# A change to a kernel

A Trainium2 kernel in raw Bass. Each change is traced through the code before it is run; then its result is given, and at the end why.

## The inputs

From the reference program:

~~~python
kernel_name = 'mk_perceiver_d2_seqx_r8_4eccc6'
~~~

The reference program's inputs, by name, type and shape:

~~~text
x: float32 [8, 32, 256]
ctx_2048: float32 [8, 512, 256]
mask_BxS2_bk0: bool [8, 512]
L0_attn_norm_w: float32 [256]
L0_attn_norm_b: float32 [256]
L0_attn_x_proj_w: float32 [256, 256]
L0_attn_dt_proj_w: float32 [256, 128]
L0_attn_dt_proj_b: float32 [256]
L0_attn_A_log: float32 [256, 64]
L0_attn_D_param: float32 [256]
L0_attn_out_proj_w: float32 [256, 256]
L0_ffn_gate_w: float32 [256, 64]
L0_ffn_bias: float32 [64]
L0_ffn_w_gate: float32 [64, 256, 96]
L0_ffn_w_up: float32 [64, 256, 96]
L0_ffn_w_down: float32 [64, 96, 256]
L0_ffn_ws_gate: float32 [256, 96]
L0_ffn_ws_up: float32 [256, 96]
L0_ffn_ws_down: float32 [96, 256]
L1_xattn_Wq: float32 [256, 256]
L1_xattn_bq: float32 [256]
L1_xattn_Wkv: float32 [256, 512]
L1_xattn_bkv: float32 [512]
L1_xattn_Wp: float32 [256, 256]
L1_xattn_bp: float32 [256]
L1_attn_W_in: float32 [1024, 256]
L1_attn_conv_w: float32 [512, 1, 4]
L1_attn_conv_b: float32 [512]
L1_attn_W_out: float32 [256, 512]
L1_attn_W_mlp1: float32 [1024, 256]
L1_attn_W_mlp2: float32 [256, 1024]
L1_ffn_gate_weight: float32 [16, 256]
L1_ffn_w_gate: float32 [16, 256, 176]
L1_ffn_w_up: float32 [16, 256, 176]
L1_ffn_w_down: float32 [16, 176, 256]
L1_ffn_ws_gate: float32 [256, 352]
L1_ffn_ws_up: float32 [256, 352]
L1_ffn_ws_down: float32 [352, 256]
~~~

## The kernel

This version passes the check below. Parts that the changes do not touch are left out, as marked.

~~~python
import concourse.bass as bass
from concourse import mybir
from contextlib import ExitStack
F32 = mybir.dt.float32
BF16 = mybir.dt.bfloat16
F16 = mybir.dt.float16
I32 = mybir.dt.int32
ALU = mybir.AluOpType
ACT = mybir.ActivationFunctionType
AX = mybir.AxisListType
ds = bass.ds
P = 128
B, L, D = 8, 32, 256
T = B * L
TC = T // P
KC = D // P
S = 512
NK = B * S
NKC = NK // P
LN_EPS = 1e-5
NEG = 1e30
ROUND = 12582912.0
# ... lines 23 to 37 left out
H, HD = 16, 16
# ... lines 39 to 43 left out
        self.eng, self.sem, self.n = eng, sem, 0
# ... lines 45 to 58 left out
    def vector(self, dve, step, out, in_, done=None, each=None):
# ... lines 60 to 86 left out
def transpose_tokens(nc, psum_bank, src, ident):
    out = psum_bank.rearrange("p (k t) -> p k t", k=KC)
    for t in range(TC):
        for k in range(KC):
            last = nc.tensor.transpose(out[:, k, t * P:(t + 1) * P], src[:, t, k * P:(k + 1) * P], ident[:, :])
    return last
def keep_warm(nc, g, bank, count, width=4):
    moving = g["onesb"][:, :].unsqueeze(1).to_broadcast([P, width, P])
    for _ in range(count):
        nc.tensor.matmul(bank[:, 0:width * P].rearrange("p (a b) -> p a b", a=width), g["identb"][:, :], moving,
                         start=True, stop=True)
def scope(nc):
    ctx = ExitStack()
    def sb(name, shape, dt=F32):
        return ctx.enter_context(nc.sbuf_tensor(name, shape, dt))
    def banks(name):
        return ctx.enter_context(nc.psum_tensor(name, [P, 8, 512], F32))
    def sem(name):
        return ctx.enter_context(nc.semaphore(name))
# ... lines 106 to 108 left out
    g["ident"] = sb("ident", [P, P])
# ... lines 110 to 112 left out
    g["before"] = sb("before_bf16", [P, P], BF16)
# ... lines 114 to 121 left out
def xattn0_stage(nc, d, g):
    ctx, sb, banks, sem = scope(nc)
    x, ident, identb = g["x"], g["ident"], g["identb"]
    with ctx:
# ... lines 126 to 139 left out
        ps = banks("a_psum")
# ... lines 141 to 157 left out
        with nc.Block() as block:
            @block.sync
            def _(sp):
                sp.dma_start(x[:, :, :], d["x"].rearrange("(t p) c -> p t c", p=P)).then_inc(g["x_in"], 16)
                sp.dma_start(mask_i[:, :, :], d["mask"]).then_inc(mask_in, 16)
                for t in range(TC):
                    half = slice(t * NK // TC, (t + 1) * NK // TC)
                    sp.dma_start(ctxT[:, :, half], d["ctxT"][:, :, half]).then_inc(ctxT_in[t], 16)
                for t in range(TC):
                    half = slice(t * NKC // TC, (t + 1) * NKC // TC)
# ... lines 168 to 172 left out
            def _(pool):
# ... lines 174 to 185 left out
            def _(dve):
# ... lines 187 to 208 left out
            def _(act):
# ... lines 210 to 222 left out
            def _(pe):
# ... lines 224 to 250 left out
def scan_stage(nc, d, g):
    ctx, sb, banks, sem = scope(nc)
    x, ident = g["x"], g["ident"]
    DCH = D // P
    NT = 4
    TILES = N // NT
    UN = 4
    EDGES = (0, 2 * NT, N // 2, 13 * NT, N)
    with ctx:
# ... lines 260 to 262 left out
        cols = sb("b_cols", [P, 4, DCH])
        A = sb("b_A", [P, DCH, N])
# ... lines 265 to 281 left out
        ps = banks("b_psum")
# ... lines 283 to 285 left out
        w_in = sem("b_w_in")
# ... lines 287 to 317 left out
        out_psum = sem("b_out_psum")
# ... lines 319 to 337 left out
        with nc.Block() as block:
            @block.sync
            def _(sp):
# ... lines 341 to 345 left out
                src = d["c_scratch"].rearrange("(g n) t -> g (n t)", n=NT)
                for q in range(4):
                    part = slice(q * TILES // 4, (q + 1) * TILES // 4)
# ... lines 349 to 351 left out
            def _(pool):
# ... lines 353 to 370 left out
            def _(dve):
# ... lines 372 to 443 left out
            def _(act):
# ... lines 445 to 451 left out
                for k in range(DCH):
                    astep(nc.scalar.activation(sp_l[:, k, :], ps[:, 4, k * T:(k + 1) * T], ACT.Abs,
                                               bias=cols[:, 2, k:k + 1]))
# ... lines 455 to 460 left out
                for t in range(TC):
                    with act.Fori(EDGES[3], EDGES[4]) as n:
                        nc.scalar.activation(bdiag[t][:, ds(n, 1), :], ident[:, :].unsqueeze(1), ACT.Copy,
                                             scale=bc[:, t, ds(n, 1)]).then_inc(act_diag_ready, 1)
                act.wait_ge(dt_ready, 1)
                act.wait_ge(edges_ready, 2)
                def decay(c, n, m, s, more):
                    act.wait_ge(h_ready, m + (UN - 1))
                    out = dA[s % 2][:, :].rearrange("p (t n b l) -> p t n b l", t=TC, n=NT, l=L)
                    src = dtT[:, c, :].rearrange("p (t b l) -> p t b l", t=TC, l=L)[:, :, :, 1:L]
                    for j in range(NT):
                        nc.scalar.activation(out[:, :, j, :, 1:L], src, ACT.Exp,
                                             scale=A[:, c, ds(n * NT + j, 1)]).then_inc(dA_ready, 1)
                tiles_of(act, decay)
            @block.tensor
            def _(pe):
# ... lines 477 to 479 left out
                transpose_tokens(nc, ps[:, 1, :], z, ident).then_inc(zT_psum, 1)
                keep_warm(nc, g, ps[:, 7, :], 13)
                pe.wait_ge(znT_ready, 1)
                pe.wait_ge(w_in, 80)
# ... lines 484 to 552 left out
                last.then_inc(out_psum, 1)
class Moe:
# ... lines 555 to 557 left out
    def parts(self, w, width):
# ... lines 559 to 585 left out
PAIRS = GRP // 2
# ... lines 587 to 624 left out
def moe0_stage(nc, d, g):
    ctx, sb, banks, sem = scope(nc)
    x, ident = g["x"], g["ident"]
    XT, GU, AT, ST, OUT, ACC = range(6)
    with ctx:
# ... lines 630 to 642 left out
        back = [sb(f"c_back{s}", [P, PAIRS, T]) for s in range(3)]
# ... lines 644 to 657 left out
        r.bias = sb("c_bias", [P, E0])
# ... lines 659 to 665 left out
        ps = banks("c_psum")
# ... lines 667 to 671 left out
        out_psum = ps[:, OUT, :].rearrange("p (q c) -> p q c", q=PAIRS)
# ... lines 673 to 710 left out
        with nc.Block() as block:
            @block.sync
            def _(sp):
                sp.dma_start(gate_w[:, :, :], d["gatec"]).then_inc(small_in, 16)
                sp.dma_start(r.bias[:, :], d["bias0"]).then_inc(small_in, 16)
# ... lines 716 to 721 left out
            def _(pool):
# ... lines 723 to 731 left out
                nc.gpsimd.tensor_tensor(xr[:, :, :], xn[:, :, :], xp[0][:, :, :], ALU.subtract).then_inc(rest_ready, 1)
                pool.wait_ge(part_ready, 2)
                pool.wait_ge(rest_ready, 1)
                nc.gpsimd.tensor_tensor(xp[2][:, :, :], xr[:, :, :], xp[1][:, :, :], ALU.subtract).then_inc(part_ready, 1)
# ... lines 736 to 746 left out
            def _(dve):
# ... lines 748 to 758 left out
                nc.vector.tensor_tensor(r.pos[:, :, :], r.pos[:, :, :], count_psum, ALU.add).then_inc(pos_ready, 1)
# ... lines 760 to 776 left out
                def keep_back(grp):
# ... lines 778 to 780 left out
                    nc.vector.tensor_copy(back[grp % 3][:, :, :], st_psum).then_inc(back_ready, 1)
                def keep_out(grp):
# ... lines 783 to 785 left out
                    nc.vector.tensor_copy(out[grp % 2][:, :, :], out_psum).then_inc(out_ready, 1)
# ... lines 787 to 800 left out
            def _(act):
                ln.scalar(act)
                act.wait_ge(xnT_done, 1)
                nc.scalar.activation(xnT[:, :, :], ps[:, OUT, :].rearrange("p (k t) -> p k t", k=KC),
                                     ACT.Copy).then_inc(xnT_ready, 1)
                act.wait_ge(xn_ready, 1)
                nc.scalar.activation(xp[0][:, :, :], xn[:, :, :], ACT.Copy).then_inc(part_ready, 1)
# ... lines 808 to 815 left out
                nc.scalar.activation(xp[1][:, :, :], xr[:, :, :], ACT.Copy).then_inc(part_ready, 1)
                act.wait_ge(shared_aT_done, 1)
                nc.scalar.activation(shared_aT[:, :, :], at_psum, ACT.Copy).then_inc(shared_aT_ready, 1)
                act.wait_ge(pads_ready, 6)
                def keep_gathered(grp):
# ... lines 821 to 823 left out
                    nc.scalar.activation(xT[grp % 2][:, :, 0:SLOTS], xt_psum, ACT.Copy).then_inc(xT_ready, 1)
# ... lines 825 to 829 left out
                def keep_aT(grp):
# ... lines 831 to 833 left out
                    nc.scalar.activation(aT[grp % 2][:, :, :], at_psum, ACT.Copy).then_inc(aT_ready, 1)
# ... lines 835 to 842 left out
            def _(pe):
# ... lines 844 to 848 left out
                transpose_tokens(nc, ps[:, OUT, :], xn, ident).then_inc(xnT_done, 1)
# ... lines 850 to 878 left out
                    last = nc.tensor.matmul(count_psum[:, t, :], g["before"][:, :], r.selb[:, t, :], start=(t == 0), stop=True)
# ... lines 880 to 958 left out
def moe_stage(nc, d, g, moe):
    ctx, sb, banks, sem = scope(nc)
    x, ident = g["x"], g["ident"]
    nm = moe.name
# ... lines 963 to 966 left out
    with ctx:
# ... lines 968 to 986 left out
        ps = banks(nm + "_psum")
# ... lines 988 to 1020 left out
        with nc.Block() as block:
            @block.sync
            def _(sp):
                sp.dma_start(gate_w[:, :, :], d[f"gate{nm}"]).then_inc(small_in, 16)
            @block.gpsimd
            def _(pool):
                nc.gpsimd.memset(r.ext[:, :, experts:], NEG).then_inc(pads_ready, 1)
            @block.vector
            def _(dve):
# ... lines 1030 to 1054 left out
            def _(act):
                ln.scalar(act)
                act.wait_ge(xnT_psum, 1)
                nc.scalar.activation(xnT[:, :, :], ps[:, 6, :].rearrange("p (k t) -> p k t", k=KC),
                                     ACT.Copy).then_inc(xnT_ready, 1)
                act.preload_act_table(ACT.Exp)
                act.wait_ge(max_ready, 1)
                nc.scalar.activation(r.scores[:, :, :], r.logit[:, :, :], ACT.Exp).then_inc(score_ready, 1)
# ... lines 1063 to 1082 left out
                def half(grp, s, t, q, i, end):
# ... lines 1084 to 1089 left out
            def _(pe):
                keep_warm(nc, g, ps[:, 7, :], 17)
                pe.wait_ge(xn_ready, 1)
                transpose_tokens(nc, ps[:, 6, :], xn, ident).then_inc(xnT_psum, 1)
# ... lines 1094 to 1132 left out
                def half(grp, s, t, q, i, end):
# ... lines 1134 to 1137 left out
                half_steps(pe, half)
K_PARTS = 3
KPS = 2
def layer1_memory(nc, d, g, sb, sem):
    g["v"] = sb("v", [P, NKC, D])
    g["vam"] = sb("v_absmax", [P, D])
    g["qs"] = sb("qs", [P, TC, H, 100], BF16)
    g["kT_stored"] = [sem(f"kT_stored{s}") for s in range(2)]
    g["w_inT"] = sb("w_inT", [P, KC, 2 * INNER])
    g["w_inT_in"] = sem("w_inT_in")
def layer1_experts(nc, d, g, sb, sem):
# ... lines 1149 to 1155 stand in the diff
    axes = [P, TC * H, HD]
    step(nc.vector.tensor_reduce(absmax, f3, AX.X, ALU.max, apply_absolute_value=True))
    step(nc.vector.tensor_scalar(s, absmax, 1.0 / 127.0, 1e-8, ALU.mult, ALU.max))
    step(nc.vector.reciprocal(rs, s))
    step(nc.vector.tensor_tensor(i3, f3, rs.unsqueeze(2).to_broadcast(axes), ALU.mult))
# ... lines 1161 to 1168 stand in the diff
        return columns(part)[0]
    p0 = part_to(q3, 0)
    step(nc.vector.tensor_tensor(r3, q3, p0, ALU.subtract))
    p1 = part_to(r3, 1)
    step(nc.vector.tensor_tensor(q3, r3, p1, ALU.subtract))
    nc.vector.tensor_copy(columns(2)[0], q3).then_inc(done, 1)
def kv_stage(nc, d, g):
    ctx, sb, banks, sem = scope(nc)
    x, ident, identb = g["x"], g["ident"], g["identb"]
    STEPS = NKC // KPS
    KEYS = KPS * P
    with ctx:
# ... lines 1181 to 1191 left out
        parts = [sb(f"k_parts{s}", [P, K_PARTS, KPS, D], BF16) for s in range(2)]
# ... lines 1193 to 1204 left out
        ps = banks("k_psum")
# ... lines 1206 to 1211 left out
        w_in = sem("k_w_in")
# ... lines 1213 to 1241 left out
        with nc.Block() as block:
            @block.sync
            def _(sp):
                sp.dma_start(bkv[:, :], d["bkv"]).then_inc(bias_in, 16)
                for dst, name in ((wq, "wq"), (bq, "bq"), (wkv, "wkv")):
                    sp.dma_start(dst[:], d[name]).then_inc(w_in, 16)
# ... lines 1248 to 1258 left out
            def _(dve):
# ... lines 1260 to 1263 left out
                dve.wait_ge(w_in, 48)
# ... lines 1265 to 1275 left out
                def quantize_keys(m, s, i, more):
# ... lines 1277 to 1286 left out
                    nc.vector.tensor_tensor(i4, k4, rs4.unsqueeze(3).to_broadcast([P, KPS, H, HD]), ALU.mult).then_inc(k_read, 1)
# ... lines 1288 to 1290 left out
                    nc.vector.tensor_tensor(kq[s][:, :, :].rearrange("p c (h e) -> p (c h) e", e=HD), i3,
                                            sc[:, :].unsqueeze(2).to_broadcast([P, KPS * H, HD]), ALU.mult).then_inc(kq_ready, 1)
                    if isinstance(m, int) and m == STEPS - 1:
# ... lines 1294 to 1296 left out
                        nc.vector.tensor_tensor(rest[s][:, :, :], kq[s][:, :, :], parts[s][:, 0],
                                                ALU.subtract).then_inc(rest_ready, 1)
# ... lines 1299 to 1301 left out
                        nc.vector.tensor_tensor(parts[s][:, 2], rest[s][:, :, :], parts[s][:, 1],
                                                ALU.subtract).then_inc(part2_ready, 1)
# ... lines 1304 to 1313 left out
            def _(pool):
                nc.gpsimd.memset(bias_rows[:, :], 0.0).then_inc(bias_ready, 1)
                pool.wait_ge(bias_in, 16)
                for q in range(K_PARTS - 1):
                    pool.wait_ge(bias_ready, 2 + 2 * q)
                    nc.gpsimd.tensor_tensor(bias_rest[q][:, :], ([bkv] + bias_rest)[q][:, :], bias_part[q][:, :],
                                            ALU.subtract).then_inc(bias_ready, 1)
                pool.sem_inc(rest_ready, 2)
                def split(m, s, i, more):
# ... lines 1323 to 1325 left out
                    nc.gpsimd.tensor_tensor(rest[s][:, :, :], kq[s][:, :, :], parts[s][:, 0], ALU.subtract).then_inc(rest_ready, 1)
                    pool.wait_ge(part1_ready, m + 1)
                    nc.gpsimd.tensor_tensor(parts[s][:, 2], rest[s][:, :, :], parts[s][:, 1], ALU.subtract).then_inc(part2_ready, 1)
                all_steps(pool, split)
            @block.scalar
            def _(act):
# ... lines 1332 to 1334 left out
                nc.scalar.activation(bias_part[0][:, :], bkv[:, :], ACT.Copy).then_inc(bias_ready, 1)
                for q in range(1, K_PARTS):
                    act.wait_ge(bias_ready, 1 + 2 * q)
                    nc.scalar.activation(bias_part[q][:, :], bias_rest[q - 1][:, :], ACT.Copy).then_inc(bias_ready, 1)
                    if q == 1:
                        act.wait_ge(xnT_psum, 1)
                        nc.scalar.activation(xnT[:, :, :], ps[:, 4, :].rearrange("p (k t) -> p k t", k=KC),
                                             ACT.Copy).then_inc(xnT_ready, 1)
                act.wait_ge(bias_ready, 2 * K_PARTS)
                for q in range(K_PARTS):
                    row = slice(32 * q, 32 * q + 1)
                    nc.scalar.activation(bias_rows[row, :], bias_part[q][row, :], ACT.Copy).then_inc(bias_ready, 1)
# ... lines 1347 to 1349 left out
                def copy_values(m, s):
                    act.wait_ge(kv_psum, m + 1)
                    nc.scalar.activation(v[:, ds(m * KPS, KPS), :], psum_kv(s, 1), ACT.Copy).then_inc(v_read, 1)
                def copy_turned(m, s, i):
                    act.wait_ge(kT_psum, m + 3)
                    act.wait_ge(kT_stored[s], i * 16 + 16)
                    nc.scalar.activation(kT[s][:, :, :], psT[s], ACT.Copy).then_inc(kT_ready, 1)
# ... lines 1357 to 1359 left out
                def split(m, s, i, more):
                    act.wait_ge(kq_ready, m + 1)
                    act.wait_ge(kT_psum, m + 1)
                    nc.scalar.activation(parts[s][:, 0], kq[s][:, :, :], ACT.Copy).then_inc(part0_ready, 1)
# ... lines 1364 to 1370 left out
                    nc.scalar.activation(parts[s][:, 1], rest[s][:, :, :], ACT.Copy).then_inc(part1_ready, 1)
# ... lines 1372 to 1380 left out
            def _(pe):
# ... lines 1382 to 1384 left out
                transpose_tokens(nc, ps[:, 4, :], xn, ident).then_inc(xnT_psum, 1)
                pe.wait_ge(xnT_ready, 1)
                pe.wait_ge(w_in, 48)
# ... lines 1388 to 1392 left out
                def project(m, s, i):
                    pe.wait_ge(cT_in[s], i * 16 + 16)
                    pe.wait_ge(k_read, m + 1)
                    pe.wait_ge(v_read, m + 1)
                    for part in range(2):
                        cols = slice(part * D, (part + 1) * D)
                        for j in range(KPS):
                            for k in range(KC):
                                nc.tensor.matmul(psum_kv(s, part)[:, j, :], cT[s][:, k, j * P:(j + 1) * P], wkv[:, k, cols],
                                                 start=(k == 0), stop=False)
                            last = nc.tensor.matmul(psum_kv(s, part)[:, j, :], g["onesb"][0:K_PARTS * 32, :],
                                                    bias_rows[:, cols], start=False, stop=True)
                    last.then_inc(kv_psum, 1)
                def turn(m, s, i, more):
                    if more:
                        project(m + 2, s, i + 1)
                    else:
                        pe.wait_ge(k_read, STEPS + 1)
                        keep_warm(nc, g, ps[:, 0, :], 12 if s == 0 else 6)
                    pe.wait_ge(part2_ready, m + 1)
                    pe.wait_ge(kT_ready, m + 1)
                    for q in range(K_PARTS):
                        for k in range(KC):
                            for j in range(KPS):
                                last = nc.tensor.transpose(psT[s][:, q * KC + k, j * P:(j + 1) * P],
                                                           parts[s][:, q, j, k * P:(k + 1) * P], identb[:, :])
                    last.then_inc(kT_psum, 1)
                pe.wait_ge(bias_ready, 3 * K_PARTS)
                for s in range(2):
                    project(s, s, 0)
                all_steps(pe, turn)
LOG255 = 5.541263545158426
HALF_ULP_ONE = 1024.0
def xattn1_stage(nc, d, g):
    ctx, sb, banks, sem = scope(nc)
    x, ident, identb = g["x"], g["ident"], g["identb"]
    QT = 4
    QUARTER = NK // QT
# ... lines 1431 to 1437 stand in the diff
    ODD = tuple(j for j in BY_PE if j % 2 == 1)
    RING = tuple(j for j in BY_PE if j < 2) + ("values",) + tuple(j for j in BY_PE if j >= 2)
    TURN_BANK = 6
    with ctx:
        wp = sb("d_wp", [P, KC, D])
        bp = sb("d_bp", [P, D])
        spent = g["w0_early"][:, :, :].rearrange("p s f -> p (s f)")
        qs = g["qs"]
        qT = sb("d_qT", [P, H, T], BF16)
        kst = [sb(f"d_kst{s}", [QROWS, NK], BF16) for s in range(2)]
        ident16 = sb("d_ident_f16", [P, P], F16)
        nm = sb("d_nmax", [P, TC, H, QT])
        zp = sb("d_zpart", [P, TC, H, QT])
        mb = sb("d_mm_log255", [P, TC, H, QT])
        log255 = sb("d_log255", [P, QT])
        rz = sb("d_rz", [P, TC, H])
        dm = sb("d_dm", [P, TC, H, QT])
        lift = [sb(f"d_lift{t}", [P, QT]) for t in range(TC)]
        e = [sb(f"d_e{j}", [P, QUARTER])[:, :] for j in range(4)] \
            + [spent[:, j * QUARTER:(j + 1) * QUARTER] for j in range(4)]
        r = [sb(f"d_rounded{t}", [P, NK], F16) for t in range(TC)]
        pT = [sb(f"d_probsT{s}", [P, TC, NKC, P], F16) for s in range(2)]
        unlift = sb("d_minus_1024", [P, P], F16)
# ... lines 1461 to 1469 stand in the diff
        flatb = flat.bitcast(BF16)
        chain = sem("d_dve_chain")
        w_in = sem("d_w_in")
        k_in = [sem(f"d_k_in{s}") for s in range(2)]
        ident_ready = sem("d_ident_ready")
        qT_psum = sem("d_qT_psum")
        qTa_ready = sem("d_qTa_ready")
        qTv_ready = sem("d_qTv_ready")
        scores_ready = sem("d_scores_ready")
        nm_ready = sem("d_nm_ready")
        mb_ready = sem("d_mb_ready")
        e_ready = sem("d_e_ready")
        lift_ready = sem("d_lift_ready")
        r_ready = sem("d_r_ready")
        turn_psum = sem("d_turn_psum")
        turned_in = [sem(f"d_turned_in{t}") for t in range(TC)]
        even_copied = sem("d_even_copied")
        odd_copied = sem("d_odd_copied")
# ... lines 1488 to 1499 stand in the diff
        def rounds(body):
            for m in range(H + 2):
                body(m)
        def quarter(m, j):
            slot = (m * APH + j) % 3
            return flat[:, slot * QUARTER:(slot + 1) * QUARTER]
        def turn_bank(m, use):
# ... lines 1507 to 1509 left out
        def head_cols(h):
            return slice(h * HD, (h + 1) * HD)
        def tile_of(a, j):
            t, f = j // QT, j % QT
            return a[t][:, f * QUARTER:(f + 1) * QUARTER]
        with nc.Block() as block:
            @block.sync
            def _(sp):
                for s in range(2):
# ... lines 1519 to 1526 stand in the diff
                    sp.dma_start(dst[:], d[name]).then_inc(w_in, 16)
                sp.dma_start(g["w_inT"][:, :, :], d["w_inT"]).then_inc(g["w_inT_in"], 16)
                def turn_unit(m, t):
                    sp.wait_ge(r_ready, m * APH + (t + 1) * QT)
                    if m >= 2:
                        sp.wait_ge(av_done, m + 1)
                    sp.dma_start_transpose(pT[m % 2][:, t, :, :], r[t][:, :]).then_inc(turned_in[t], 16)
                for m in range(H):
                    if 0 in BY_DMA:
                        turn_unit(m, 0)
                    if m + 2 < H:
                        sp.wait_ge(scores_ready, m * APH + APH)
                        load_keys((m + 2) * HD, m % 2)
                    if 1 in BY_DMA:
                        turn_unit(m, 1)
            @block.gpsimd
# ... lines 1543 to 1559 stand in the diff
                            pool.wait_ge(turn_psum, (m - 1) * len(BY_PE) + BY_PE.index(j) + 1)
                        elif m >= 1 and f == 0:
                            pool.wait_ge(turned_in[t], m * 16)
                        nc.gpsimd.tensor_scalar(tile_of(r, j), e[j], lift[t][:, f:f + 1], HALF_ULP_ONE, ALU.mult,
                                                ALU.add).then_inc(r_ready, 1)
                for m in range(H):
                    round_head(m, m % 2)
            @block.vector
            def _(dve):
                step = Steps(dve, chain)
                nc.vector.tensor_copy(ident16[:, :], identb[:, :]).then_inc(ident_ready, 1)
                step(nc.vector.memset(log255[:, 0:QT - 1], 0.0))
                step(nc.vector.memset(log255[:, QT - 1:QT], LOG255))
                for b in (1, 3):
                    dve.wait_ge(qT_psum, b + 1)
                    nc.vector.tensor_copy(qT[0:QROWS, b * HPB:(b + 1) * HPB, :],
                                          flatb[0:QROWS, b * HPB * T:(b + 1) * HPB * T]
                                          .rearrange("p (h t) -> p h t", h=HPB)).then_inc(qTv_ready, 1)
                def value_scale():
                    dve.wait_ge(vall_ready, 1)
                    step(nc.vector.tensor_scalar(sv[:, :], vall[:, :], 1.0 / 127.0, 1e-8, ALU.mult, ALU.max))
                    nc.vector.reciprocal(rsv[:, :], sv[:, :]).then_inc(rsv_ready, 1)
                def search(m, j):
                    t, f = j // QT, j % QT
                    dve.wait_ge(scores_ready, m * APH + (j + 1))
                    nc.vector.tensor_reduce(nm[:, t, m:m + 1, f:f + 1], quarter(m, j).unsqueeze(1), AX.X, ALU.max,
                                            negate=True).then_inc(nm_ready, 1)
                    if f == QT - 1:
                        dve.wait_ge(nm_ready, m * APH + (j + 1))
                        nc.vector.tensor_tensor_scan(mb[:, t, m, :], nm[:, t, m, :], log255[:, :], NEG, ALU.min,
                                                     ALU.add).then_inc(mb_ready, 1)
                def copy_even(m, j):
                    t, f = j // QT, j % QT
                    dve.wait_ge(turn_psum, m * len(BY_PE) + (BY_PE.index(j) + 1 - len(BY_PE)))
                    if 3 <= m < H + 2:
                        dve.wait_ge(av_done, m)
                    nc.vector.tensor_scalar(pT[1 - m % 2][:, t, f * CPQ:(f + 1) * CPQ, :].rearrange("p c q -> p (c q)"),
                                            turn_tile(m, j), -HALF_ULP_ONE, None, ALU.add).then_inc(even_copied, 1)
                def finish(m):
# ... lines 1599 to 1640 stand in the diff
                for b in (0, 2):
                    act.wait_ge(qT_psum, b + 1)
                    nc.scalar.activation(qT[0:QROWS, b * HPB:(b + 1) * HPB, :],
                                         flatb[0:QROWS, b * HPB * T:(b + 1) * HPB * T]
                                         .rearrange("p (h t) -> p h t", h=HPB), ACT.Copy).then_inc(qTa_ready, 1)
                def exps(m, j):
                    t, f = j // QT, j % QT
                    act.wait_ge(nm_ready, m * APH + (j + 1))
                    if 1 <= m < H:
                        act.wait_ge(r_ready, m * APH + (j + 1 - APH))
                    nc.scalar.activation(e[j].unsqueeze(1), quarter(m, j).unsqueeze(1), ACT.Exp, bias=nm[:, t, m:m + 1, f],
                                         accum_out=zp[:, t, m:m + 1, f]).then_inc(e_ready, 1)
                    if f == QT - 1:
                        act.wait_ge(mb_ready, m * TC + (t + 1))
                        nc.scalar.activation(lift[t][:, :].unsqueeze(1), nm[:, t, m:m + 1, :], ACT.Exp, scale=-1.0,
                                             bias=mb[:, t, m:m + 1, QT - 1]).then_inc(lift_ready, 1)
                def copy_odd(m, j):
                    t, f = j // QT, j % QT
                    act.wait_ge(turn_psum, m * len(BY_PE) + (BY_PE.index(j) + 1 - len(BY_PE)))
                    if 3 <= m < H + 2:
# ... lines 1661 to 1678 stand in the diff
                    for t in range(TC):
                        q = hd * TC + t
                        last = nc.tensor.transpose(flatb[0:QROWS, q * P:(q + 1) * P], qs[:, t, hd, 0:QROWS], identb[:, :])
                    if hd % HPB == HPB - 1:
                        last.then_inc(qT_psum, 1)
                pe.sem_inc(av_done, 2)
                pe.wait_ge(qTa_ready, 2)
                pe.wait_ge(qTv_ready, 2)
                pe.wait_ge(ident_ready, 2)
                def scores(m, j):
                    t, f = j // QT, j % QT
                    if j == 0:
                        pe.wait_ge(k_in[m % 2], (m // 2 + 1) * LOADED)
                    if 1 <= m < H or j >= 3:
                        pe.wait_ge(e_ready, m * APH + (j - 2))
                    for b in range(QUARTER // 512):
                        at = f * QUARTER + b * 512
                        last = nc.tensor.matmul(quarter(m, j)[:, b * 512:(b + 1) * 512], qT[0:QROWS, m:m + 1, t * P:(t + 1) * P],
                                                kst[m % 2][0:QROWS, at:at + 512], start=True, stop=True)
                    last.then_inc(scores_ready, 1)
                def bank_free(m, use):
                    at = m * len(RING) + RING.index(use) - 2
                    while at >= 0:
                        back, before = at // len(RING), RING[at % len(RING)]
                        if before == "values" and back >= 2:
                            pe.wait_ge(o_ready, back - 1)
                            return
                        if before != "values" and 1 <= back <= H:
                            copied, some = ((even_copied, EVEN), (odd_copied, ODD))[before % 2]
                            pe.wait_ge(copied, (back - 1) * len(some) + some.index(before) + 1)
# ... lines 1709 to 1715 stand in the diff
                                                   ident16[:, :])
                    last.then_inc(turn_psum, 1)
                def values(m, t):
                    out = ps[:, turn_bank(m, "values"), t * HD:(t + 1) * HD]
                    if t == 0:
                        bank_free(m, "values")
                        pe.wait_ge(vh_ready, m - 1)
# ... lines 1723 to 1727 left out
                    for b in range(NKC):
                        last = nc.tensor.matmul(out, pT[m % 2][:, t, b, :], vh[m % 2][:, b, :], start=(b == 0),
                                                stop=(b == NKC - 1 and t not in BY_DMA))
                        if t in BY_DMA:
                            last = nc.tensor.matmul(out, unlift[:, :], vh[m % 2][:, b, :], start=False, stop=(b == NKC - 1))
                    if t == TC - 1:
                        last.then_inc(av_done, 1)
                def tensor_head(m):
                    for j in range(APH):
                        if m < H:
                            scores(m, j)
                        if j == 2 and 2 <= m < H + 2:
                            values(m, 1)
# ... lines 1741 to 1758 stand in the diff
    step(nc.vector.reciprocal(ss[:, :, 1], ss[:, :, 1]))
    step(nc.vector.tensor_scalar(ss[:, :, 1], ss[:, :, 1], D ** 0.5, None, ALU.mult))
    nc.vector.tensor_tensor(out[:, :, :], in_[:, :, :], ss[:, :, 1:2].to_broadcast([P, TC, D]), ALU.mult).then_inc(done, 1)
def conv_stage(nc, d, g):
    ctx, sb, banks, sem = scope(nc)
    x, ident = g["x"], g["ident"]
    EC = INNER // P
    MC = MLP // P
    with ctx:
        w_in = g["w_inT"]
# ... lines 1769 to 1784 left out
        ps = banks("e_psum")
# ... lines 1786 to 1799 left out
        out_psum = sem("e_out_psum")
# ... lines 1801 to 1805 left out
        with nc.Block() as block:
            @block.sync
            def _(sp):
# ... lines 1809 to 1814 left out
            def _(dve):
# ... lines 1816 to 1823 left out
                for c in range(EC):
# ... lines 1825 to 1828 left out
                    src = xz(c).rearrange("p (b l) -> p b l", l=L)
# ... lines 1830 to 1839 left out
                dve.wait_ge(out_psum, 1)
                for t in range(TC):
                    nc.vector.tensor_tensor(y1[:, t, :], y[:, t, :], ps[:, 4 + t, 0:D], ALU.add).then_inc(y_ready, 1)
# ... lines 1843 to 1851 left out
            def _(act):
# ... lines 1853 to 1858 left out
                def copy_hT(dst, count):
                    act.wait_ge(hT_psum, count)
                    nc.scalar.activation(dst[:, :, :], ps[:, 6 + count - 1, :].rearrange("p (k t) -> p k t", k=KC),
                                         ACT.Copy).then_inc(hT_ready, 1)
# ... lines 1863 to 1877 left out
            def _(pe):
                keep_warm(nc, g, ps[:, 5, :], 28)
                pe.wait_ge(hn_ready, 1)
                transpose_tokens(nc, ps[:, 6, :], hn, ident).then_inc(hT_psum, 1)
# ... lines 1882 to 1897 left out
                last.then_inc(out_psum, 1)
                keep_warm(nc, g, ps[:, 6, :], 12)
                pe.wait_ge(hn_ready, 2)
                transpose_tokens(nc, ps[:, 7, :], hn, ident).then_inc(hT_psum, 1)
# ... lines 1902 to 1915 left out
def store_stage(nc, d, g):
    ctx, sb, banks, sem = scope(nc)
    with ctx:
        out_done = sem("out_done")
        with nc.Block() as block:
            @block.sync
            def _(sp):
# ... lines 1923 to 1925 left out
    ctx, sb, banks, sem = scope(nc)
# ... lines 1927 to 1939 left out
def kernel(**inputs):
# ... lines 1941 to 1943 left out
    def rows(a):
# ... lines 1945 to 2008 left out
    d["c_scratch"] = nc.dram_tensor("c_scratch", (N, T), F32).ap()
# ... lines 2010 to 2013 left out
~~~

## The check

Each version is built for the chip and then run in the instruction-level simulator with its race detector on. The run must end, and the outputs must be finite and agree with the reference within bounds. A version can fail by a data race, a semaphore race, a deadlock, NaN or inf, wrong values, a read of memory that it has not written, or a refusal by the build. The simulator fills memory that was never written with NaN and refuses most reads of bytes that still belong to an earlier tile.

## Change 1, to the kernel above

~~~diff
--- before.py
+++ after.py
@@ -1149,7 +1149,8 @@
     g["w1"] = sb("w1", [P, NG1, SLOT1])
     g["shared1"] = sb("shared1", [P, SLOT1])
     g["w1_in"] = sem("w1_in")
-PRODUCTS = ((0, 0), (0, 1), (0, 2), (1, 0), (1, 1), (2, 0))
+PRODUCTS = ((0, 0), (1, 0), (2, 0), (0, 1), (1, 1), (0, 2))
+KEY_RUNS = ((0, 0, 3), (1, 3, 5), (2, 5, 6))
 QROWS = len(PRODUCTS) * HD
 def quantize_queries(nc, step, src, scaled, out, rest, s, rs, absmax, qs, done):
     f3, i3, q3, r3 = (a[:, :, :].rearrange("p t (h e) -> p (t h) e", e=HD) for a in (src, scaled, out, rest))
@@ -1161,8 +1162,11 @@
     step(nc.vector.tensor_scalar(i3, i3, ROUND, ROUND, ALU.add, ALU.subtract))
     step(nc.vector.tensor_tensor(q3, i3, s.unsqueeze(2).to_broadcast(axes), ALU.mult))
     def columns(part):
-        by_row = qs[:, :, :, 0:QROWS].rearrange("p t h (e j) -> p (t h) e j", j=len(PRODUCTS))
-        return [by_row[:, :, :, j] for j, (pq, _) in enumerate(PRODUCTS) if pq == part]
+        found = []
+        for _, lo, hi in KEY_RUNS:
+            run = qs[:, :, :, lo * HD:hi * HD].rearrange("p t h (e j) -> p (t h) e j", j=hi - lo)
+            found += [run[:, :, :, j - lo] for j in range(lo, hi) if PRODUCTS[j][0] == part]
+        return found
     def part_to(src_, part):
         for c in columns(part):
             step(nc.vector.tensor_copy(c, src_))
@@ -1431,7 +1435,7 @@
     CPQ = QUARTER // P
     APH = TC * QT
     HPB = 4
-    LOADED = 16 * len(PRODUCTS)
+    LOADED = 16 * len(KEY_RUNS)
     BY_DMA = (0,)
     BY_PE = tuple(j for j in range(APH) if j // QT not in BY_DMA)
     EVEN = tuple(j for j in BY_PE if j % 2 == 0)
@@ -1461,9 +1465,10 @@
         vall = sb("d_v_absmax", [P, D])
         sv = sb("d_v_scale", [P, D])
         rsv = sb("d_v_rscale", [P, D])
-        vhf = [sb(f"d_vh_scaled{s}", [P, NKC, HD]) for s in range(2)]
+        vhi = sb("d_vh_scaled", [P, NKC, HD])
         vh = [sb(f"d_vh{s}", [P, NKC, HD], F16) for s in range(2)]
         o = sb("d_o", [P, TC, D])
+        back = sb("d_back_scale", [P, TC, D])
         oT = sb("d_oT", [P, KC, T])
         ps = banks("d_psum")
         flat = ps[:, :, :].rearrange("p a b -> p (a b)")
@@ -1488,12 +1493,15 @@
         av_done = sem("d_av_done")
         vall_ready = sem("d_vall_ready")
         rsv_ready = sem("d_rsv_ready")
-        vhf_ready = sem("d_vhf_ready")
+        vhi_ready = sem("d_vhi_ready")
         vh_ready = sem("d_vh_ready")
         o_ready = sem("d_o_ready")
         dm_ready = sem("d_dm_ready")
         de_ready = sem("d_de_ready")
+        z_ready = sem("d_z_ready")
         o_scaled = sem("d_o_scaled")
+        r_vector = sem("d_r_vector")
+        r_scalar = sem("d_r_scalar")
         oT_psum = sem("d_oT_psum")
         oT_ready = sem("d_oT_ready")
         out_psum = sem("d_out_psum")
@@ -1519,8 +1527,9 @@
                     sp.wait_ge(g["kT_stored"][s], 16 * (NKC // KPS // 2 + 1))
                 parts = d["kT_scratch"].rearrange("(q c) n -> q c n", q=K_PARTS)
                 def load_keys(row, s):
-                    for j, (_, pk) in enumerate(PRODUCTS):
-                        sp.dma_start(kst[s][j:QROWS:len(PRODUCTS), :], parts[pk, row:row + HD, :]).then_inc(k_in[s], 16)
+                    for pk, lo, hi in KEY_RUNS:
+                        src = parts[pk, row:row + HD, :].unsqueeze(1).to_broadcast([HD, hi - lo, NK])
+                        sp.dma_start(kst[s][lo * HD:hi * HD, :], src).then_inc(k_in[s], 16)
                 for s in range(2):
                     load_keys(s * HD, s)
                 for dst, name in ((wp, "wp"), (bp, "bp")):
@@ -1543,17 +1552,26 @@
             def _(pool):
                 nc.gpsimd.partition_all_reduce(vall[:, :], g["vam"][:, :], P, RMAX).then_inc(vall_ready, 1)
                 nc.gpsimd.memset(unlift[:, :], -HALF_ULP_ONE).then_inc(ident_ready, 1)
-                pool.wait_ge(rsv_ready, 1)
-                def scale_values(m, s):
+                def whole_values(m, s):
                     cols = slice(m * HD, (m + 1) * HD)
+                    if m == 0:
+                        pool.wait_ge(rsv_ready, 1)
+                    else:
+                        pool.wait_ge(vh_ready, m)
+                    nc.gpsimd.tensor_tensor(vhi[:, :, :], g["v"][:, :, cols],
+                                            rsv[:, cols].unsqueeze(1).to_broadcast([P, NKC, HD]), ALU.mult).then_inc(vhi_ready, 1)
+                    pool.wait_ge(vhi_ready, m + 1)
                     if m >= 2:
-                        pool.wait_ge(vh_ready, m - 1)
-                    nc.gpsimd.tensor_tensor(vhf[s][:, :, :], g["v"][:, :, cols],
-                                            rsv[:, cols].unsqueeze(1).to_broadcast([P, NKC, HD]), ALU.mult).then_inc(vhf_ready, 1)
+                        pool.wait_ge(av_done, m + 1)
+                    nc.gpsimd.tensor_scalar(vh[s][:, :, :], vhi[:, :, :], ROUND, ROUND, ALU.add,
+                                            ALU.subtract).then_inc(vh_ready, 1)
                 def round_head(m, s):
-                    scale_values(m, s)
                     for j in range(APH):
                         t, f = j // QT, j % QT
+                        if j == QT:
+                            whole_values(m, s)
+                        if m == H - 1 and j in (APH - 2, APH - 1):
+                            continue
                         pool.wait_ge(lift_ready, m * TC + (t + 1))
                         pool.wait_ge(e_ready, m * APH + (j + 1))
                         if m >= 1 and j in BY_PE:
@@ -1599,42 +1617,48 @@
                     dve.wait_ge(av_done, m + 1)
                     nc.vector.tensor_copy(o[:, :, head_cols(m - 2)], ps[:, turn_bank(m, "values"), 0:TC * HD]
                                           .rearrange("p (t e) -> p t e", t=TC)).then_inc(o_ready, 1)
-                def round_values(m):
-                    s = m % 2
-                    dve.wait_ge(vhf_ready, m + 1)
-                    if 2 <= m < H:
-                        dve.wait_ge(av_done, m + 1)
-                    nc.vector.tensor_scalar(vh[s][:, :, :], vhf[s][:, :, :], ROUND, ROUND, ALU.add, ALU.subtract)\
-                      .then_inc(vh_ready, 1)
+                def scale_back(half):
+                    rows = slice(0, (H - 1) * HD) if half == 0 else head_cols(H - 1)
+                    return nc.vector.tensor_tensor(o[:, :, rows], o[:, :, rows], back[:, :, rows], ALU.mult)
+                def round_last():
+                    dve.wait_ge(mb_ready, H * TC)
+                    nc.vector.tensor_tensor(dm[:, :, :, :], mb[:, :, :, QT - 1:QT].to_broadcast([P, TC, H, QT]), nm[:, :, :, :],
+                                            ALU.subtract).then_inc(dm_ready, 1)
+                    j = APH - 2
+                    dve.wait_ge(lift_ready, H * TC)
+                    dve.wait_ge(e_ready, H * APH)
+                    dve.wait_ge(turn_psum, (H - 1) * len(BY_PE))
+                    nc.vector.tensor_scalar(tile_of(r, j), e[j], lift[1][:, QT - 2:QT - 1], HALF_ULP_ONE, ALU.mult,
+                                            ALU.add).then_inc(r_vector, 1)
+                    dve.wait_ge(de_ready, 1)
+                    step(nc.vector.tensor_tensor(zp[:, :, :, :], zp[:, :, :, :], dm[:, :, :, :], ALU.mult))
+                    step(nc.vector.tensor_reduce(rz[:, :, :], zp[:, :, :, :], AX.X, ALU.add))
+                    step(nc.vector.reciprocal(rz[:, :, :], rz[:, :, :]))
+                    step(nc.vector.tensor_tensor(back[:, :, :].rearrange("p t (h e) -> p t h e", e=HD),
+                                                 sv[:, :].rearrange("p (h e) -> p h e", e=HD).unsqueeze(1).to_broadcast([P, TC, H, HD]),
+                                                 rz[:, :, :].unsqueeze(3).to_broadcast([P, TC, H, HD]), ALU.mult))
                 def vector_head(m):
+                    if m == H:
+                        round_last()
+                    if m == H + 1:
+                        dve.wait_ge(o_ready, H - 1)
+                        scale_back(0).then_inc(o_scaled, 1)
                     for j in range(APH):
                         if m < H:
                             search(m, j)
-                        if m == 0 and j == 2:
+                        if m == 0 and j == 3:
                             value_scale()
                         if j in EVEN and 1 <= m < H + 1:
                             copy_even(m, j)
                         if j == 2 and 2 <= m < H + 2:
                             finish(m)
-                        if j == 5 and m < H:
-                            round_values(m)
                 rounds(vector_head)
-                nc.vector.tensor_tensor(dm[:, :, :, :], mb[:, :, :, QT - 1:QT].to_broadcast([P, TC, H, QT]), nm[:, :, :, :],
-                                        ALU.subtract).then_inc(dm_ready, 1)
-                dve.wait_ge(de_ready, 1)
-                dve.wait_ge(e_ready, APH * H)
-                step(nc.vector.tensor_tensor(zp[:, :, :, :], zp[:, :, :, :], dm[:, :, :, :], ALU.mult))
-                step(nc.vector.tensor_reduce(rz[:, :, :], zp[:, :, :, :], AX.X, ALU.add))
-                step(nc.vector.reciprocal(rz[:, :, :], rz[:, :, :]))
                 dve.wait_ge(o_ready, H)
-                o4 = o[:, :, :].rearrange("p t (h e) -> p t h e", e=HD)
-                step(nc.vector.tensor_tensor(o4, o4, rz[:, :, :].unsqueeze(3).to_broadcast([P, TC, H, HD]), ALU.mult))
-                nc.vector.tensor_tensor(o[:, :, :], o[:, :, :], sv[:, :].unsqueeze(1).to_broadcast([P, TC, D]),
-                                        ALU.mult).then_inc(o_scaled, 1)
+                scale_back(1).then_inc(o_scaled, 1)
                 dve.wait_ge(w_in, 32)
                 step(nc.vector.tensor_tensor(x[:, :, :], x[:, :, :], bp[:, :].unsqueeze(1).to_broadcast([P, TC, D]), ALU.add))
                 dve.wait_ge(out_psum, 1)
-                step(nc.vector.tensor_tensor(x[:, :, :], x[:, :, :], ps[:, 1, :].rearrange("p (t c) -> p t c", t=TC), ALU.add))
+                step(nc.vector.tensor_tensor(x[:, :, :], x[:, :, :], ps[:, 1:1 + TC, 0:D], ALU.add))
             @block.scalar
             def _(act):
                 act.preload_act_table(ACT.Exp)
@@ -1661,18 +1685,29 @@
                         act.wait_ge(av_done, m)
                     nc.scalar.activation(pT[1 - m % 2][:, t, f * CPQ:(f + 1) * CPQ, :].rearrange("p c q -> p (c q)"),
                                          turn_tile(m, j), ACT.Copy, bias=-HALF_ULP_ONE).then_inc(odd_copied, 1)
+                def round_last():
+                    j = APH - 1
+                    act.wait_ge(lift_ready, H * TC)
+                    act.wait_ge(e_ready, H * APH)
+                    act.wait_ge(turn_psum, (H - 1) * len(BY_PE))
+                    nc.scalar.activation(tile_of(r, j).unsqueeze(1), e[j].unsqueeze(1), ACT.Copy, bias=HALF_ULP_ONE,
+                                         scale=lift[1][:, QT - 1:QT]).then_inc(r_scalar, 1)
+                    act.wait_ge(dm_ready, 1)
+                    nc.scalar.activation(dm[:, :, :, :], dm[:, :, :, :], ACT.Exp).then_inc(de_ready, 1)
+                def keep_oT(k):
+                    act.wait_ge(oT_psum, k + 1)
+                    nc.scalar.activation(oT[:, k, :], ps[:, 0, k * T:(k + 1) * T], ACT.Copy).then_inc(oT_ready, 1)
                 def scalar_head(m):
+                    if m == H:
+                        round_last()
                     for j in range(APH):
                         if j in ODD and 1 <= m < H + 1:
                             copy_odd(m, j)
                         if m < H:
                             exps(m, j)
                 rounds(scalar_head)
-                act.wait_ge(dm_ready, 1)
-                nc.scalar.activation(dm[:, :, :, :], dm[:, :, :, :], ACT.Exp).then_inc(de_ready, 1)
-                act.wait_ge(oT_psum, 1)
-                nc.scalar.activation(oT[:, :, :], ps[:, 0, :].rearrange("p (k t) -> p k t", k=KC),
-                                     ACT.Copy).then_inc(oT_ready, 1)
+                for k in range(KC):
+                    keep_oT(k)
             @block.tensor
             def _(pe):
                 for hd in range(H):
@@ -1709,7 +1744,12 @@
                             return
                         at -= 2
                 def turn(m, j):
-                    pe.wait_ge(r_ready, m * APH + (j + 1 - APH))
+                    if m == H and j == APH - 2:
+                        pe.wait_ge(r_vector, 1)
+                    elif m == H and j == APH - 1:
+                        pe.wait_ge(r_scalar, 1)
+                    else:
+                        pe.wait_ge(r_ready, m * APH + (j + 1 - APH))
                     bank_free(m, j)
                     for b in range(CPQ):
                         last = nc.tensor.transpose(turn_tile(m, j)[:, b * P:(b + 1) * P], tile_of(r, j)[:, b * P:(b + 1) * P],
@@ -1741,18 +1781,25 @@
                         if j in BY_PE and 1 <= m < H + 1:
                             turn(m, j)
                         if j == 1 and 2 <= m < H + 2:
+                            if m == H + 1:
+                                turn_out(0)
                             values(m, 0)
+                def turn_out(k):
+                    pe.wait_ge(o_scaled, k + 1)
+                    for t in range(TC):
+                        last = nc.tensor.transpose(ps[:, 0, k * T + t * P:k * T + (t + 1) * P], o[:, t, k * P:(k + 1) * P], ident[:, :])
+                    last.then_inc(oT_psum, 1)
+                def project(k):
+                    pe.wait_ge(oT_ready, k + 1)
+                    for t in range(TC):
+                        last = nc.tensor.matmul(ps[:, 1 + t, 0:D], oT[:, k, t * P:(t + 1) * P], wp[:, k, :],
+                                                start=(k == 0), stop=(k == KC - 1))
+                    return last
                 rounds(tensor_head)
-                keep_warm(nc, g, ps[:, 2, :], 3)
-                pe.wait_ge(o_scaled, 1)
-                transpose_tokens(nc, ps[:, 0, :], o, ident).then_inc(oT_psum, 1)
-                keep_warm(nc, g, ps[:, 2, :], 2)
-                pe.wait_ge(oT_ready, 1)
-                for t in range(TC):
-                    for k in range(KC):
-                        last = nc.tensor.matmul(ps[:, 1, t * D:(t + 1) * D], oT[:, k, t * P:(t + 1) * P], wp[:, k, :],
-                                                start=(k == 0), stop=(k == KC - 1))
-                last.then_inc(out_psum, 1)
+                pe.wait_ge(w_in, 32)
+                project(0)
+                turn_out(1)
+                project(1).then_inc(out_psum, 1)
 def rms_norm(nc, dve, step, out, in_, ss, root_ready, count, done):
     dve.wait_ge(root_ready, count)
     step(nc.vector.tensor_scalar(ss[:, :, 1], ss[:, :, 1], 1e-12, None, ALU.max))
~~~

### Trace

1. The diff, hunk by hunk.
- `PRODUCTS` is reordered, `KEY_RUNS` is new, and `columns` now builds views of `qs` run by run.
- `LOADED` goes from 96 to 48. `load_keys` issues three broadcast DMAs into `kst[s]`.
- Two `vhf` buffers become one `vhi`, and `back` [P,2,256] is added. New semaphores are `vhi_ready`, `z_ready`, `r_vector` and `r_scalar`.
- Pool: `scale_values` becomes `whole_values` at j == 4, and tiles 6 and 7 of head 15 are skipped.
- Vector: `round_values` goes; `round_last` and `scale_back` arrive; the output is read from banks 1 and 2.
- Scalar: `round_last` and `keep_oT` arrive.
- PE: `turn` waits on `r_vector`/`r_scalar` for the last two tiles. `turn_out` and `project` replace the tail, and `keep_warm` goes.

2. Do the query columns match the key rows? The query column of product j is lo*16 + e*(hi-lo) + (j-lo). The key DMA walks source [16, hi-lo, 4096] in the order e, copy, row, so destination row lo*16 + e*(hi-lo) + i holds key channel e. For run 0, the rows of e=1 are 3, 4, 5, and the columns of e=1 are 3, 4, 5 with query parts 0, 1, 2. Run 1 has query parts 0, 1 with key part 1, and run 2 has query part 0 with key part 2. The set of six products is the old one. `columns(0)` gives j = 0, 3, 5; `columns(1)` gives 1, 4; `columns(2)` gives 2. All 96 columns are written, so the match holds.

3. Is the DMA legal? The destination is `kst[s][lo * HD:hi * HD, :]`, [48, 4096] for run 0, and the source is [16, 3, 4096] with a zero step. Element counts agree, 196608 each. Only the DRAM side has the extra dimension, and the SBUF side steps partitions in dim 0 alone. The Trainium skill's DMA page says that a source may repeat, while a destination must name each element once; it does. Each 8 KiB row is contiguous. Whether the builder insists on equal ranks cannot be read from the printed lines, and this remains an open risk.

4. Key counts: three DMAs of 16 give 48 per load. PE waits `(m // 2 + 1) * LOADED`: 48 at m=0, 96 at m=2, 384 at m=14. The next load into a slot follows `scores_ready` of head m, which follows the full 48 of the earlier load, so two loads cannot mix their increments.

5. `vhi` and `vh`. Head 0 waits `rsv_ready` 1. DVE runs `value_scale` at j == 3 after search(0,3), and Pool's tiles 0 to 3 need only their exponentials and lift of t=0, which ACT makes from searches 0 to 3. No cycle forms. Head m waits `vh_ready` m, so the previous read of `vhi` is over before it is overwritten. `pool.wait_ge(vhi_ready, m + 1)` orders Pool's read after its own write. All increments of `vh_ready` now come from Pool. PE's `vh_ready, m - 1` in round m needs head m-2: 1 at m=2, 16 at m=17, and Pool delivers 16.

6. Can Pool's `av_done, m + 1` at j == 4 deadlock? `av_done` starts at 2 and is m+1 after round m's values, which read `vh[m % 2]` of head m-2, exactly the slot to be overwritten. PE reaches values(m,1) at j == 2, after scores(m,2) with `e_ready` 8m. Exp of (m,0) needs `r_ready` 8(m-1)+1, from Pool's previous round. The copies for head m-2 belong to round m-1. Nothing there needs Pool's tile 4 of head m. The wait is met.

7. The skipped increments: `r_ready` ends at 15*8+6 = 126. Its largest waits are 120 in `exps`, 124 in `turn_unit(15,0)`, and 125 and 126 in turn(16,4) and turn(16,5). Turn(16,6) and turn(16,7) use the new semaphores, one increment each. No wait on 127 or 128 remains in the printed lines.

8. `round_last` on both engines. Tile 6 of `r` was last read by turn(15,6), increment 59, and tile 7 by turn(15,7), increment 60; both engines wait for 60. PE's turn(15,7) has `bank_free` at ring position 77, which is tile 5, odd copy of round 15, made by ACT before its round 16. `e_ready` 128 and `lift_ready` 32 cover `e[6]`, `e[7]`, `lift[1]` and the accumulated `zp`. DVE posts `dm_ready` before it waits for `de_ready`, and ACT needs nothing else from DVE's round 16 before it posts `de_ready`. ACT's Copy takes an immediate bias and a [P,1] scale. Passing code uses each form on Copy, and the skill's ScalarE page gives scale and bias as immediates or per-partition pointers. It computes e*lift+1024 before the fp16 store, and that store rounds as on Pool.

9. `back` is sv*rz: 3 free dimensions at most, with both SBUF inputs starting at partition 0. `step` wraps it; the body of `Steps` is left out, but the chained reduce and reciprocal lean on it in the same way. Changing (o*rz)*sv to o*(sv*rz) moves only last bits.

10. `scale_back(0)` covers columns 0:240, heads 0 to 14. `o_ready` is 15 after finish(16), and that is the wait. `scale_back(1)` covers 240:256 after `o_ready` 16. Is `turn_out(0)` in PE round 17 racing finish(17)? It reads columns 0:128 and finish(17) writes 240:256, so they are disjoint. Its wait on `o_scaled` 1 needs DVE's round 16, which needs turn(16,6), already issued. DVE reaches `scale_back(0)` before it waits for values(17), so no cycle.

11. Banks. Scores used banks 0 to 5. DVE's wait on `e_ready` 128, before `o_scaled` 1, frees them for PE. `turn_out(0)` writes bank 0, columns 0:256. `keep_oT(0)` reads that bank; could `turn_out(1)` write it meanwhile? `project(0)` waits for `oT_ready` 1 first and stands before `turn_out(1)` on the queue, so the read is over. ACT's second read waits for `oT_psum` 2.

12. `project` keeps one group in bank 1 and one in bank 2 across `turn_out(1)` in bank 0. A start clears its own bank alone, so both partial sums survive. Added waits cover `wp` through `w_in` 32, the sum of two DMAs. `out_psum` rides the last matmul, and TensorE matmuls complete in order. DVE reads `ps[:, 1:1 + TC, 0:D]`, [P,2,256], the shape of `x`. `turn_out` and `project` are defined before `rounds(tensor_head)` runs.

13. Space: two `vhf` of 2 KiB become one `vhi` of 2 KiB plus `back` of 2 KiB, so growth is nil. `z_ready` is unused and harmless.

14. Weighing: no fault was found in orders, counts or values. The riskiest new access is the bank 0 reuse between ACT's read and `turn_out(1)`, closed by `pe.wait_ge(oT_ready, k + 1)` in `project(0)`. What remains is acceptance by the builder of the rank-3 source against a rank-2 destination, with small rounding shifts behind it. The forecast is a pass.

Verdict before the run: it passes the check (chance of passing: 80 in 100).

### Result

The version passed the check. It also gave the right result on a Trainium2 chip.

## Why change 1 passed

A near version failed with a data race:

~~~text
RaceCondition: Single-core race (core 0)
READ(d_mm_log255) without proper synchronization with prior op WRITE(d_mm_log255) which is DVE instruction #643, but this READ is only synchronized with DVE instructions through #642.
[cut]
~~~

From that version to this one:

~~~diff
--- before.py
+++ after.py
@@ -1622,4 +1622,5 @@
                     return nc.vector.tensor_tensor(o[:, :, rows], o[:, :, rows], back[:, :, rows], ALU.mult)
                 def round_last():
+                    dve.wait_ge(mb_ready, H * TC)
                     nc.vector.tensor_tensor(dm[:, :, :, :], mb[:, :, :, QT - 1:QT].to_broadcast([P, TC, H, QT]), nm[:, :, :, :],
                                             ALU.subtract).then_inc(dm_ready, 1)
~~~

The riskiest place is the start of the vector `round_last`. The last `nc.vector.tensor_tensor_scan` of head 15 writes `mb` and raises `mb_ready` to H * TC = 32. `search(15, 7)` is the last work in DVE round 15, since `copy_even` runs only at j = 4 and 6. The very next DVE compute instruction forms `dm` from `mb`. `dve.wait_ge(mb_ready, H * TC)` orders that read after the scan.

The near version lacked only this line. Its message names the read of `d_mm_log255`, a write by DVE #643, and synchronization only through #642. The message does not name the reader; likely it is this subtraction, with the scan as #643. The other input, `nm`, was already covered by the wait on `nm_ready` 128 before the scan.

The deciding rule is in the message and in the Trainium skill's VectorE page: program order and the DRAIN do not make a same-engine read-after-write safe. Before the change, `dm` was formed after all rounds. The `av_done` wait in `finish` then reached the scan through PE, rounding, `lift_ready` and the scalar wait on `mb_ready`. Moving `dm` to the start of round 16 removed that cover. The near version on a chip: not run.

The trace in hindsight. The forecast was right. However, step 8 passes over the deciding access: it covers `e[6]`, `e[7]`, `lift[1]` and `zp`, but never names the read of `mb` or the wait on `mb_ready` 32. Step 14 then ranks the bank 0 reuse as riskiest; that reuse is indeed ordered by `oT_ready`, but the near run failed elsewhere. The counts in steps 4, 7, 8 and 10 (384, 126, 60, 15) recompute. Step 9 rests on the left-out body of `Steps`. The result settles step 3's doubt: the build accepts the rank-3 broadcast source against the rank-2 destination. It also settles step 14's doubt about small rounding shifts.

To carry over. When a block moves from the tail of a Vector queue to a point just after the instruction that writes its input, check that a wait that covers that writer (on its own semaphore or through another engine) or an explicit drain still stands between them, because the waits that covered it before may now come later.
